# A change to a kernel

A Trainium2 kernel in raw Bass. Each change is traced through the code before it is run; then its result is given, and at the end why.

## The inputs

From the reference program:

~~~python
kernel_name = 'mk_seq_preln_d1_jaxref_r4_ef20d3'
_drawn_inputs = setup_inputs
def setup_inputs(seed: int=0):
    np.random.seed(seed)
    _w = jnp.asarray
    def _L0_attn_setup():
        import jax, jax.numpy as jnp
        import numpy as np
        B, L, DM, ED, N, R, K = (2, 256, 256, 512, 16, 64, 4)
        key = jax.random.key(seed)
        ks = jax.random.split(key, 8)
        s = 0.02
        x = jax.random.normal(ks[0], (B, L, DM), jnp.float32)
        in_proj_w = jax.random.normal(ks[1], (2 * ED, DM), jnp.float32) * s
        conv_w = jax.random.normal(ks[2], (ED, 1, K), jnp.float32) * 0.3
        x_proj_w = jax.random.normal(ks[3], (R + 2 * N, ED), jnp.float32) * s
        dt_proj_w = jax.random.normal(ks[4], (ED, R), jnp.float32) * R ** (-0.5)
        dt_proj_b = jax.random.uniform(ks[5], (ED,), jnp.float32, minval=-4.6, maxval=-2.3)
        A_log = jnp.log(jnp.tile(jnp.arange(1, N + 1, dtype=jnp.float32), (ED, 1)))
        D = jnp.ones((ED,), jnp.float32)
        out_proj_w = jax.random.normal(ks[6], (DM, ED), jnp.float32) * s
        return dict(x=x, in_proj_w=in_proj_w, conv_w=conv_w, x_proj_w=x_proj_w, dt_proj_w=dt_proj_w, dt_proj_b=dt_proj_b, A_log=A_log, D=D, out_proj_w=out_proj_w)
    _L0_attn_in = _L0_attn_setup()
    def _L0_ffn_setup():
        import jax, jax.numpy as jnp
        import numpy as np
        D_MODEL = 256
        EXPERT_DIM = 128
        N_EXPERTS = 8
        TOP_K = 2
        def _sq_relu(h):
            return jnp.square(jax.nn.relu(h))
        key = jax.random.key(seed)
        ks = jax.random.split(key, 6)
        s = 0.02
        x = jax.random.normal(ks[0], (2, 512, D_MODEL), dtype=jnp.float32)
        Ws1 = jax.random.normal(ks[1], (D_MODEL, EXPERT_DIM), dtype=jnp.float32) * s
        Ws2 = jax.random.normal(ks[2], (EXPERT_DIM, D_MODEL), dtype=jnp.float32) * s
        W1 = jax.random.normal(ks[3], (N_EXPERTS, D_MODEL, EXPERT_DIM), dtype=jnp.float32) * s
        W2 = jax.random.normal(ks[4], (N_EXPERTS, EXPERT_DIM, D_MODEL), dtype=jnp.float32) * s
        Wr = jax.random.normal(ks[5], (D_MODEL, N_EXPERTS), dtype=jnp.float32) * s
        return {'x': x, 'Ws1': Ws1, 'Ws2': Ws2, 'W1': W1, 'W2': W2, 'Wr': Wr}
    _L0_ffn_in = _L0_ffn_setup()
    _d = {'L0_attn_x': _L0_attn_in['x'], 'L0_attn_in_proj_w': _L0_attn_in['in_proj_w'], 'L0_attn_conv_w': _L0_attn_in['conv_w'], 'L0_attn_x_proj_w': _L0_attn_in['x_proj_w'], 'L0_attn_dt_proj_w': _L0_attn_in['dt_proj_w'], 'L0_attn_dt_proj_b': _L0_attn_in['dt_proj_b'], 'L0_attn_A_log': _L0_attn_in['A_log'], 'L0_attn_D': _L0_attn_in['D'], 'L0_attn_out_proj_w': _L0_attn_in['out_proj_w'], 'L0_ffn_Ws1': _L0_ffn_in['Ws1'], 'L0_ffn_Ws2': _L0_ffn_in['Ws2'], 'L0_ffn_W1': _L0_ffn_in['W1'], 'L0_ffn_W2': _L0_ffn_in['W2'], 'L0_ffn_Wr': _L0_ffn_in['Wr']}
    _x0 = _d['L0_attn_x']
    _d['L0_attn_x'] = jax.random.normal(jax.random.fold_in(jax.random.key(seed), 1), (8, 1024, 256), dtype=_x0.dtype)
    del _x0
    return _d
def setup_inputs(seed=0):
    import zlib
    import numpy as np
    out = dict(_drawn_inputs(seed))
    spreads = {'L0_attn_D': (1.0, 0.2)}
    factors = {}
    for name, (base, spread) in spreads.items():
        noise = np.random.default_rng([zlib.crc32(name.encode()), seed]).standard_normal(out[name].shape)
        drawn = base * np.exp(spread * noise) if base else spread * noise
        out[name] = jnp.asarray(drawn.astype(out[name].dtype))
    for name, factor in factors.items():
        out[name] = (out[name] * factor).astype(out[name].dtype)
    return out
~~~

## The kernel

This version passes the check below. Parts that the changes do not touch are left out, as marked.

~~~python
from contextlib import ExitStack
import concourse.bass as bass
from concourse import mybir
F32 = mybir.dt.float32
I32 = mybir.dt.int32
ALU = mybir.AluOpType
ACT = mybir.ActivationFunctionType
P = 128
CH = 512
EPS = 1e-5
EXPS = "natural_log_exp_and_others"
BANK_A = {0: [("xp", 1, 0)], 2: [("trc", 2, 1)], 3: [("o", -2, 1)], 4: [("xp", 1, 1)], 7: [("z", 1, 0)],
          8: [("xp", 1, 2)], 12: [("xp", 1, 3)], 16: [("dbc", 1, 0)], 20: [("bt", 1, 0)], 24: [("z", 1, 2)],
          26: [("ut", 1, 0)], 28: [("yt", 0, 0)], 29: [("yt", 0, 1)], 30: [("z", 1, 3)]}
BANK_B = {1: [("trc", 2, 0)], 2: [("o", -2, 0)], 4: [("yt", -1, 3)], 5: [("ut", 0, 1)], 6: [("dt", 0, 2)],
          9: [("ut", 0, 2)], 10: [("res", -1, 0)], 14: [("res", -1, 1)], 16: [("dt", 0, 3)], 19: [("ut", 0, 3)],
          20: [("dt", 1, 0)], 22: [("otr", -1, 0)], 23: [("otr", -1, 1), ("z", 1, 1)], 24: [("hl", -1, 0)],
          26: [("hl", -1, 1)], 28: [("ht", -1, 0)], 29: [("yt", 0, 2)], 30: [("dt", 1, 1)]}
def bank_uses(places, n_chunks, steps, before):
    at = {u: i for i, u in enumerate(before)}
    for c in range(-1, n_chunks + 2):
        for s in range(steps):
            for stage, off, i in places.get(s, ()):
                if 0 <= c + off < n_chunks and (stage, c + off, i) not in at:
                    at[stage, c + off, i] = len(at)
    return at
def mamba_moe(nc, x, in_wT, conv_w, x_wT, dt_wT, dt_b, A_log, D, out_wT, Ws1, Ws2, W1, W2, Wr, out):
    NB, L, DM = x.shape
    ED = out_wT.shape[0]
    N = A_log.shape[1]
    K = conv_w.shape[2]
    R = dt_wT.shape[0]
    F = Ws1.shape[1]
    NE = Wr.shape[1]
    G = ED // P
    KD = DM // P
    TB = CH // P
    HV = L // CH
    NQ = NB * HV
    FX = R + 2 * N
    Q = 2
    RT = 4
    KT = P // RT
    J = CH // P
    NP = N // Q
    S = G * NP
    NR = N // RT
    QC = G * NR
    DR, HR, XR, BR, UR = 6, 5, 6, 8, 2
    assert HV == 2 and KD == 2 and FX == 96 and N == 16 and F == P and G == 4 and S == 32
    x_v = x.rearrange("b (h t p) d -> (b h) p t d", h=HV, p=P)
    out_v = out.rearrange("b (h t p) d -> (b h) p t d", h=HV, p=P)
    c_dram = nc.dram_tensor("c_scratch", (HV, N, CH), F32, kind="Internal").ap()
    x2_dram = nc.dram_tensor("x2_scratch", (NQ, P, KD, CH), F32, kind="Internal").ap()
    a_use = bank_uses(BANK_A, NQ, S, [("trc", 0, 1)])
    b_use = bank_uses(BANK_B, NQ, S, [("trc", 0, 0)])
    def on(c):
        return 0 <= c < NQ
    with ExitStack() as ctx:
        def sb(name, shape, dt=F32):
            return ctx.enter_context(nc.sbuf_tensor(name, shape, dt))
        def pb(name, cols=512):
            return ctx.enter_context(nc.psum_tensor(name, [P, cols], F32))
        def sem(name):
            return ctx.enter_context(nc.semaphore(name))
        w_in = sb("w_in", [P, KD, 2 * ED])
        w_conv = sb("w_conv", [P, G, K])
# ... lines 68 to 89 left out
        xnT = [sb(f"xnT{i}", [P, KD, CH]) for i in range(2)]
        xp = sb("xp", [P, G, K - 1 + CH])
        xc = sb("xc", [P, XR, CH])
        gate = [sb(f"gate{i}", [P, TB, ED]) for i in range(2)]
        dbc = sb("dbc", [FX + 1, CH])
# ... lines 95 to 122 left out
        BX = pb("BX", RT * CH)
        Y = [pb("Y0"), pb("Y1")]
        PA, PB = pb("PA"), pb("PB")
        def x_in(c):
            return x2n if c == 1 else xt
        def bank_of(stage, c, i):
            if (stage, c, i) in a_use:
                return PA, a_use[stage, c, i], s_pa, s_pa_out
            return PB, b_use[stage, c, i], s_pb, s_pb_out
        s_win, s_wt, s_x, s_x1, s_xr = sem("s_win"), sem("s_wt"), sem("s_x"), sem("s_x1"), sem("s_xr")
        s_cst, s_cb, s_x2o, s_out = sem("s_cst"), sem("s_cb"), sem("s_x2o"), sem("s_out")
        s_const, s_ident, s_aneg, s_mask, s_wdt = (sem("s_const"), sem("s_ident"), sem("s_aneg"), sem("s_mask"),
                                                   sem("s_wdt"))
        s_da, s_bx, s_scan, s_hl, s_y0, s_hc, s_y, s_gm = (sem("s_da"), sem("s_bx"), sem("s_scan"), sem("s_hl"),
                                                           sem("s_y0"), sem("s_hc"), sem("s_y"), sem("s_gm"))
        s_pa, s_pa_out, s_pb, s_pb_out = sem("s_pa"), sem("s_pa_out"), sem("s_pb"), sem("s_pb_out")
        s_st, s_mv, s_ve, s_rs, s_neg, s_sh, s_xn = (sem("s_st"), sem("s_mv"), sem("s_ve"), sem("s_rs"),
                                                     sem("s_neg"), sem("s_sh"), sem("s_xn"))
        s_halo, s_xp, s_tap, s_xc, s_gate, s_abs, s_ex, s_ln, s_u, s_xcd, s_bd = (
            sem("s_halo"), sem("s_xp"), sem("s_tap"), sem("s_xc"), sem("s_gate"), sem("s_abs"), sem("s_ex"), sem("s_ln"), sem("s_u"),
            sem("s_xcd"), sem("s_bd"))
        s_res, s_st2, s_mv2, s_ve2, s_rs2, s_neg2, s_sh2, s_xn2 = (
            sem("s_res"), sem("s_st2"), sem("s_mv2"), sem("s_ve2"), sem("s_rs2"), sem("s_neg2"), sem("s_sh2"),
# ... lines 146 to 150 left out
        r_w, r_x, r_acc, r_h, r_re, r_sq, r_y, r_add, r_out = (
            sem("r_w"), sem("r_x"), sem("r_acc"), sem("r_h"), sem("r_re"), sem("r_sq"), sem("r_y"), sem("r_add"),
            sem("r_out"))
        def pe_bx(e, m):
            c, i = divmod(m, QC)
            g, p = divmod(i, NR)
            e.wait_ge(s_scan, RT * m)
            if p == 0:
                _, n, _, out = bank_of("ut", c, g)
                e.wait_ge(out, n + 1)
            if g == 0:
                e.wait_ge(s_bd, NR * c + p + 1)
            for j in range(J):
                for q in range(RT):
                    rows = slice(q * KT, (q + 1) * KT)
                    mm = e.matmul(BX[:, q * CH + j * P:q * CH + (j + 1) * P], uT[rows, g, j, :],
                                  bd[rows, (NR * c + p) % BR, j, :, :].rearrange("p t n -> p (t n)"), start=True,
                                  stop=True, tile_position=(q * KT, 0))
            mm.then_inc(s_bx, 1)
        def pe_skip(e, c, g):
            m = G * c + g
            e.wait_ge(s_gm, max(0, m - 1))
            e.wait_ge(s_xcd, m + 1)
            for t in range(TB):
                mm = e.matmul(Y[m % 2][:, t * P:(t + 1) * P], xc[:, m % XR, t * P:(t + 1) * P], ident[:, :],
                              is_transpose=True, start=(t == 0), stop=False, skip_group_check=True)
            mm.then_inc(s_y0, 1)
        def pe_sum(e, k):
            c, i = divmod(k, S)
            g, p = divmod(i, NP)
            e.wait_ge(s_hc, k + 1)
            for q in range(Q):
# ... lines 183 to 186 left out
            mm.then_inc(s_y, 1)
        def pe_trc(e, c, kk):
            bank, n, done, out = bank_of("trc", c, kk)
            e.wait_ge(s_xn, c + 1)
            e.wait_ge(out, n)
            for t in range(TB):
                mm = e.transpose(bank[:, t * P:(t + 1) * P], x_in(c)[:, t, kk * P:(kk + 1) * P], ident[:, :])
            mm.then_inc(done, 1)
        def pe_xp(e, c, g):
            e.wait_ge(s_pa_out, max(a_use["xp", c, g], a_use["trc", c, 1] + 1))
            if g == 0:
                e.wait_ge(s_pb_out, b_use["trc", c, 0] + 1)
            for kk in range(KD):
                mm = e.matmul(PA[:, :], w_in[:, kk, g * P:(g + 1) * P], xnT[c % 2][:, kk, :], start=(kk == 0),
                              stop=(kk == KD - 1))
            mm.then_inc(s_pa, 1)
        def pe_z(e, c, t):
            bank, n, done, out = bank_of("z", c, t)
            e.wait_ge(out, n)
            for kk in range(KD):
                mm = e.matmul(bank[:, :], xnT[c % 2][:, kk, t * P:(t + 1) * P], w_in[:, kk, ED:2 * ED], start=(kk == 0),
                              stop=(kk == KD - 1))
            mm.then_inc(done, 1)
        def pe_dbc(e, c, part):
            if part == 0:
                e.wait_ge(s_pa_out, a_use["dbc", c, 0])
            for g in (2 * part, 2 * part + 1):
                e.wait_ge(s_xc, G * c + g + 1)
                mm = e.matmul(PA[0:FX, :], w_x[:, g, :], xc[:, (G * c + g) % XR, :], start=(g == 0), stop=(g == G - 1))
            if part:
                mm.then_inc(s_pa, 1)
        def pe_bt(e, c):
            e.wait_ge(s_pa_out, max(a_use["bt", c, 0], a_use["dbc", c, 0] + 1))
            for j in range(J):
                mm = e.transpose(PA[:, j * FX:(j + 1) * FX], dbc[0:FX, j * P:(j + 1) * P], ident[0:FX, 0:FX])
            mm.then_inc(s_pa, 1)
        def pe_dt(e, c, g):
            bank, n, done, out = bank_of("dt", c, g)
            e.wait_ge(out, n)
            e.wait_ge(s_pa_out, a_use["dbc", c, 0] + 1)
            e.matmul(bank[:, :], w_dt[:, g * P:(g + 1) * P],
                     dbc[:, :].rearrange("f (j q t) -> f q j t", j=J, q=RT), start=True, stop=True).then_inc(done, 1)
        def pe_ut(e, c, g):
            bank, n, done, out = bank_of("ut", c, g)
            e.wait_ge(out, n)
            e.wait_ge(s_u, G * c + g + 1)
            for j in range(J):
                mm = e.transpose(bank[:, j * P:(j + 1) * P], u[:, (G * c + g) % UR, j * P:(j + 1) * P], ident[:, :])
            mm.then_inc(done, 1)
        def pe_yt(e, c, g):
            bank, n, done, out = bank_of("yt", c, g)
            e.wait_ge(out, n)
            e.wait_ge(s_gm, G * c + g + 1)
            for t in range(TB):
                mm = e.transpose(bank[:, t * P:(t + 1) * P], gate[c % 2][:, t, g * P:(g + 1) * P], ident[:, :])
            mm.then_inc(done, 1)
# ... lines 243 to 252 left out
        def pe_otr(e, c, kk):
            e.wait_ge(s_pb_out, b_use["otr", c, kk])
            e.wait_ge(s_xn2, c + 1)
            for t in range(TB):
                mm = e.transpose(PB[:, t * P:(t + 1) * P], x2n[:, t, kk * P:(kk + 1) * P], ident[:, :])
            mm.then_inc(s_pb, 1)
        def pe_hidden(e, c, kk):
            e.wait_ge(s_pb_out, max(b_use["hl", c, kk], b_use["otr", c, 1] + 1))
            for t2 in range(2):
                t = 2 * kk + t2
                for k2 in range(KD):
                    mm = e.matmul(PB[:, t2 * (F + NE):(t2 + 1) * (F + NE)], x2T[:, k2, t * P:(t + 1) * P], w_hr[:, k2, :],
                                  start=(k2 == 0), stop=(k2 == KD - 1))
            mm.then_inc(s_pb, 1)
        def pe_htr(e, c):
            e.wait_ge(s_pb_out, b_use["ht", c, 0])
            e.wait_ge(s_relu, 2 * (c + 1))
            for t in range(TB):
                mm = e.transpose(PB[:, t * P:(t + 1) * P], h_tok[:, t, :], ident[:, :])
            mm.then_inc(s_pb, 1)
        def pe_shared(e, c, kk):
            bank, n, done, out = bank_of("o", c, kk)
            e.wait_ge(out, n)
            e.wait_ge(s_pb_out, b_use["ht", c, 0] + 1)
            for t2 in range(2):
                t = 2 * kk + t2
                mm = e.matmul(bank[:, t2 * DM:(t2 + 1) * DM], hT[:, t * P:(t + 1) * P], w_s2[:, :], start=True,
                              stop=True)
            mm.then_inc(done, 1)
        def tensor(e):
            e.wait_ge(s_ident, 1)
            pe_trc(e, 0, 0)
            pe_trc(e, 0, 1)
            e.wait_ge(s_win, 16)
            for c in range(-1, NQ + 2):
                for s in range(S):
                    k = S * c + s
                    if s == 16 and on(c):
                        pe_dt(e, c, 3)
                    if on(c + 1):
                        if s in (0, 4, 8, 12):
                            pe_xp(e, c + 1, s // 4)
                        if s == 7:
                            pe_z(e, c + 1, 0)
                        if c == -1 and s == 16:
                            e.wait_ge(s_wt, 16 * 10)
                            e.wait_ge(s_wdt, 2)
                            e.wait_ge(s_const, 7)
                        if s in (16, 18):
                            pe_dbc(e, c + 1, s // 2 - 8)
                        if s == 20:
                            pe_bt(e, c + 1)
                            pe_dt(e, c + 1, 0)
                        if s == 24:
                            pe_z(e, c + 1, 2)
                        if s == 26:
                            pe_ut(e, c + 1, 0)
# ... lines 310 to 354 left out
            e.wait_ge(s_any, 1)
            e.matmul(PA[0:1, 0:1], any_p[:, :], ones[:, :], start=True, stop=True).then_inc(s_any, 1)
        def act_exp(e, k):
            c, i = divmod(k, S)
            g, p = divmod(i, NP)
            e.wait_ge(s_scan, max(0, Q * (k - DR + 1)))
            if p == 0:
                _, n, _, out = bank_of("dt", c, g)
                e.wait_ge(out, n + 1)
            for q in range(Q):
                n = Q * p + q
                e.activation(da[:, k % DR, q, :], delta[:, g, :], ACT.Exp,
                             scale=a_neg[:, g, n:n + 1]).then_inc(s_da, 1)
        def act_norm(e, c):
            e.wait_ge(s_sh, c + 1)
            for t in range(TB):
                ins = e.activation(x_in(c)[:, t, :], x_in(c)[:, t, :], ACT.Identity, bias=shift[:, t:t + 1], scale=rstd[:, t:t + 1])
            ins.then_inc(s_xn, 1)
        def act_trc(e, c, kk):
            bank, n, done, out = bank_of("trc", c, kk)
            e.wait_ge(done, n + 1)
            if on(c - 2):
                e.wait_ge(s_pa, a_use["z", c - 2, TB - 1] + 1)
            e.activation(xnT[c % 2][:, kk, :], bank[:, :], ACT.Copy).then_inc(out, 1)
        def act_halo(e, c):
            if on(c - 1):
                e.wait_ge(s_xp, G * c)
                e.wait_ge(s_pa_out, a_use["xp", c - 1, G - 1] + 1)
            if c % HV == 0:
                e.activation(xp[:, :, 0:K - 1], halo0[:, :, :], ACT.Copy).then_inc(s_halo, 1)
            else:
                e.activation(xp[:, :, 0:K - 1], xp[:, :, CH:CH + K - 1], ACT.Copy).then_inc(s_halo, 1)
        def act_xp(e, c, g):
            e.wait_ge(s_halo, c + 1)
            e.wait_ge(s_pa, a_use["xp", c, g] + 1)
            e.activation(xp[:, g, K - 1:], PA[:, :], ACT.Copy).then_inc(s_xp, 1)
            e.wait_ge(s_xp, G * c + g + 1)
            e.activation(PA[:, :], PA[:, :], ACT.Copy, scale=w_conv[:, g, K - 1:K]).then_inc(s_tap, 1)
        def act_z(e, c, t):
            bank, n, done, out = bank_of("z", c, t)
            e.wait_ge(done, n + 1)
            if t == 0 and c >= 2:
                e.wait_ge(s_pb, b_use["yt", c - 2, G - 1] + 1)
            e.activation(gate[c % 2][:, t, :], bank[:, :], ACT.Copy).then_inc(out, 1)
        def act_silu_x(e, c):
            e.wait_ge(s_pa_out, a_use["xp", c, G - 1] + 1)
            for g in range(G):
                v = xc[:, (G * c + g) % XR, :]
                e.activation(v, v, ACT.Silu).then_inc(s_xc, 1)
            e.preload_act_table_set(EXPS)
        def act_silu_z(e, c):
            e.wait_ge(s_pb_out, b_use["z", c, 1] + 1)
            e.wait_ge(s_pa_out, a_use["z", c, TB - 1] + 1)
            e.activation(gate[c % 2][:, :, :], gate[c % 2][:, :, :], ACT.Silu).then_inc(s_gate, 1)
            e.preload_act_table_set(EXPS)
        def act_dbc(e, c):
            e.wait_ge(s_pa, a_use["dbc", c, 0] + 1)
            if on(c - 1):
                e.wait_ge(s_pa, a_use["bt", c - 1, 0] + 1)
                e.wait_ge(s_pb, b_use["dt", c - 1, G - 1] + 1)
                e.wait_ge(s_cst, 16 * RT * c)
            e.activation(dbc[0:FX, :].rearrange("f (j q t) -> f q j t", j=J, q=RT),
                         PA[0:FX, :].rearrange("f (q j t) -> f q j t", j=J, q=RT), ACT.Copy).then_inc(s_pa_out, 1)
        def act_softplus(e, c, g):
            m = G * c + g
            v = u[:, m % UR, :]
            bank, n, done, _ = bank_of("dt", c, g)
            e.wait_ge(done, n + 1)
            if m >= UR:
                _, n, done, _ = bank_of("ut", *divmod(m - UR, G))
                e.wait_ge(done, n + 1)
            e.activation(v, bank[:, :], ACT.Abs).then_inc(s_abs, 1)
            e.wait_ge(s_abs, m + 1)
            e.activation(v, v, ACT.Exp, scale=-1.0).then_inc(s_ex, 1)
            e.wait_ge(s_ex, m + 1)
            e.activation(v, v, ACT.Ln, bias=1.0).then_inc(s_ln, 1)
        def act_skip(e, c, g):
            m = G * c + g
            e.wait_ge(s_u, m + 1)
            e.wait_ge(s_pa, a_use["dbc", c, 0] + 1)
            v = xc[:, m % XR, :]
            e.activation(v, v, ACT.Copy, scale=d_skip[:, g:g + 1]).then_inc(s_xcd, 1)
        def act_ut(e, c, g):
            bank, n, done, out = bank_of("ut", c, g)
            e.wait_ge(done, n + 1)
            e.wait_ge(s_bx, max(0, QC * (c - 1) + NR * (g + 1)))
            e.activation(uT[:, g, :, :], bank[:, :].rearrange("p (j e) -> p j e", j=J), ACT.Copy).then_inc(out, 1)
        def act_yt(e, c, g):
            bank, n, done, out = bank_of("yt", c, g)
            e.wait_ge(done, n + 1)
            if on(c - 1):
                e.wait_ge(s_pb, b_use["res", c - 1, 1] + 1)
            e.activation(ygT[:, g, :], bank[:, :], ACT.Copy).then_inc(out, 1)
        def act_norm2(e, c):
            e.wait_ge(s_sh2, c + 1)
            e.wait_ge(s_res, 2 * (c + 1))
            if on(c - 1):
                e.wait_ge(s_pa, a_use["o", c - 1, 1] + 1)
            for t in range(TB):
                ins = e.activation(x2n[:, t, :], x1[:, t, :], ACT.Identity, bias=shift2[:, t:t + 1],
                                   scale=rstd2[:, t:t + 1])
            ins.then_inc(s_xn2, 1)
        def act_otr(e, c, kk):
            e.wait_ge(s_pb, b_use["otr", c, kk] + 1)
            if on(c - 1):
                e.wait_ge(s_pb, b_use["hl", c - 1, 1] + 1)
                e.wait_ge(s_x2o, 16 * c)
            e.activation(x2T[:, kk, :], PB[:, :], ACT.Copy).then_inc(s_pb_out, 1)
        def act_gap(e, c):
            e.wait_ge(s_gap, c + 1)
            e.activation(gap_e[:, :], gap[:, :], ACT.Exp).then_inc(s_ge, 1)
            e.wait_ge(s_ge, c + 1)
            e.activation(den[:, c, :], gap_e[:, :], ACT.Identity, bias=1.0).then_inc(s_den, 1)
        def act_hidden(e, c, kk):
            e.wait_ge(s_pb, b_use["hl", c, kk] + 1)
            e.activation(h_tok[:, 2 * kk:2 * kk + 2, :],
                         PB[:, 0:2 * (F + NE)].rearrange("p (t f) -> p t f", t=2)[:, :, 0:F],
                         ACT.Relu).then_inc(s_relu, 1)
        def act_htr(e, c):
            e.wait_ge(s_pb, b_use["ht", c, 0] + 1)
            e.activation(hT, PB[:, :], ACT.Square).then_inc(s_pb_out, 1)
        def scalar(e):
            e.preload_act_table_set(EXPS)
            e.wait_ge(s_ident, 1)
            act_norm(e, 0)
            act_trc(e, 0, 0)
            act_trc(e, 0, 1)
            e.wait_ge(s_wt, 16 * 10)
            e.activation(a_neg[:, :, :], a_log[:, :, :], ACT.Exp).then_inc(s_aneg, 1)
            e.wait_ge(s_aneg, 1)
            e.activation(a_neg[:, :, :], a_neg[:, :, :], ACT.Copy, scale=-1.0).then_inc(s_aneg, 1)
            e.wait_ge(s_aneg, 2)
            for c in range(-1, NQ + 2):
                for s in range(S):
                    k = S * c + s
                    if on(c + 1):
                        if s == 0:
                            act_halo(e, c + 1)
                        if s in (0, 4, 8, 12):
                            act_xp(e, c + 1, s // 4)
                        if s == 20:
                            act_softplus(e, c + 1, 0)
# ... lines 497 to 544 left out
                            act_htr(e, c - 1)
                        if s == 30:
                            act_gap(e, c - 1)
                    if s == 23 and on(c + 1):
                        act_z(e, c + 1, 1)
                    if s == 27 and on(c + 3):
                        act_norm(e, c + 3)
                    if s == 30 and on(c + 1):
                        act_z(e, c + 1, 3)
                    if s == 0 and c == -1:
                        act_norm(e, 1)
                    if s in (1, 2) and on(c + 2):
                        act_trc(e, c + 2, s - 1)
                    if s == 2 and on(c):
                        act_silu_z(e, c)
        def dve_scan(e, k):
            c, i = divmod(k, S)
            g, p = divmod(i, NP)
            h = c % HV
            e.wait_ge(s_bx, k // 2 + 1)
# ... lines 565 to 567 left out
            for q in range(Q):
                n = Q * p + q
                e.wait_ge(s_da, Q * k + q + 1)
                e.tensor_tensor_scan(hs[:, k % HR, q, :], da[:, k % DR, q, :],
                                     BX[:, :].rearrange("p (t n) -> p n t", n=RT)[:, n % RT, :],
                                     hlast[:, g, n:n + 1] if h else 0.0, ALU.mult, ALU.add).then_inc(s_scan, 1)
        def dve_stats(e, c, half):
            if c:
                e.wait_ge(s_mv, TB * c)
            e.wait_ge(s_x1 if c == 1 else s_x, 16 * max(c, 1) if c != 1 else 16)
            for t in (2 * half, 2 * half + 1):
                e.bn_stats(st[:, t, :], x_in(c)[:, t, :]).then_inc(s_st, 1)
        def dve_aggr(e, c):
            e.wait_ge(s_st, TB * (c + 1))
            e.wait_ge(s_sh, c)
            e.wait_ge(s_neg, c)
            for t in range(TB):
                e.bn_aggr(mv[:, t, :], st[:, t, :]).then_inc(s_mv, 1)
        def dve_tap(e, c, g, kk):
            m = G * c + g
            if kk == 0:
                e.wait_ge(s_tap, (K - 1) * m + 1)
                e.wait_ge(s_xp, m + 1)
            else:
                e.wait_ge(s_tap, (K - 1) * m + kk + 1)
            if kk < K - 2:
                e.scalar_tensor_tensor(out=PA[:, :], in0=xp[:, g, kk:kk + CH], scalar=w_conv[:, g, kk:kk + 1],
                                       in1=PA[:, :], op0=ALU.mult, op1=ALU.add).then_inc(s_tap, 1)
            else:
                e.wait_ge(s_y0, max(0, m - XR + 1))
                e.scalar_tensor_tensor(out=xc[:, m % XR, :], in0=xp[:, g, kk:kk + CH], scalar=w_conv[:, g, kk:kk + 1],
                                       in1=PA[:, :], op0=ALU.mult, op1=ALU.add).then_inc(s_pa_out, 1)
        def dve_stats2(e, c, kk):
            e.wait_ge(s_res, 2 * c + kk + 1)
            for t in (2 * kk, 2 * kk + 1):
                e.bn_stats(st2[:, t, :], x1[:, t, :]).then_inc(s_st2, 1)
        def dve_aggr2(e, c):
            e.wait_ge(s_st2, TB * (c + 1))
            e.wait_ge(s_sh2, c)
            for t in range(TB):
                e.bn_aggr(mv2[:, t, :], st2[:, t, :]).then_inc(s_mv2, 1)
        def dve_delta(e, c, g):
            m = G * c + g
            e.wait_ge(s_ln, m + 1)
            if c:
                e.wait_ge(s_da, Q * (S * (c - 1) + NP * (g + 1)))
                e.wait_ge(s_u, m - G + 1)
            bank, _, _, out = bank_of("dt", c, g)
            e.scalar_tensor_tensor(out=delta[:, g, :], in0=bank[:, :], scalar=0.0, in1=u[:, m % UR, :], op0=ALU.max,
                                   op1=ALU.add).then_inc(out, 1)
        def dve_bd(e, c, p):
            if p == 0:
                e.wait_ge(s_pa, a_use["bt", c, 0] + 1)
            if NR * c + p >= BR:
                cc, pp = divmod(NR * c + p - BR, NR)
                e.wait_ge(s_bx, QC * cc + NR * (G - 1) + pp + 1)
            lo = R + RT * p
            b_p = PA[:, 0:J * FX].rearrange("p (j f) -> p j f", j=J)[:, :, lo:lo + RT]
            e.tensor_tensor(
                bd[:, (NR * c + p) % BR, :, :, :],
                b_p.rearrange("p j (o n) -> p j o n", o=1).broadcast_to([P, J, KT, RT]),
                mask[:, :].rearrange("p (o t w) -> p o t w", o=1, w=1).broadcast_to([P, J, KT, RT]),
                ALU.mult).then_inc(s_bd, 1)
            if p == NR - 1:
                e.wait_ge(s_bd, NR * (c + 1))
                e.nop().then_inc(s_pa_out, 1)
        def dve_gate(e, c, g):
            m = G * c + g
            part = gate[c % 2][:, :, g * P:(g + 1) * P]
            e.wait_ge(s_y, S * c + NP * (g + 1))
            e.wait_ge(s_gate, c + 1)
            e.tensor_tensor(part, part, Y[m % 2][:, :].rearrange("p (t c) -> p t c", t=TB), ALU.mult).then_inc(s_gm, 1)
        def dve_residual(e, c, kk):
            e.wait_ge(s_xr, 16 * (c + 1))
            e.wait_ge(s_pb, b_use["res", c, kk] + 1)
            e.tensor_tensor(x1[:, 2 * kk:2 * kk + 2, :], x1[:, 2 * kk:2 * kk + 2, :],
                            PB[:, :].rearrange("p (t d) -> p t d", t=2), ALU.add).then_inc(s_pb_out, 1)
            e.wait_ge(s_pb_out, b_use["res", c, kk] + 1)
            e.nop().then_inc(s_res, 1)
        def dve_top(e, c, kk):
# ... lines 648 to 654 left out
            e.tensor_tensor(is_top[:, c, 2 * kk:2 * kk + 2, :], lg,
                            top8[:, 2 * kk:2 * kk + 2, 0:1].broadcast_to([P, 2, NE]), ALU.is_ge).then_inc(s_pb_out, 1)
        def dve_prob(e):
            e.wait_ge(s_den, NQ)
            e.wait_ge(s_pb_out, b_use["hl", NQ - 1, 1] + 1)
            e.scalar_tensor_tensor(out=prob[:, :, :, :].rearrange("p q t n -> p (q t) n"),
                                   in0=den[:, :, :].rearrange("p q (t o) -> p (q t) o", o=1).broadcast_to([P, NQ * TB, NE]),
                                   scalar=1.0, in1=is_top[:, :, :, :].rearrange("p q t n -> p (q t) n"), op0=ALU.is_le,
                                   op1=ALU.mult).then_inc(s_prob, 1)
        def dve_shared(e, c, kk):
            bank, n, done, out = bank_of("o", c, kk)
            e.wait_ge(done, n + 1)
            e.wait_ge(s_xn2, c + 1)
            e.tensor_tensor(x1[:, 2 * kk:2 * kk + 2, :], x1[:, 2 * kk:2 * kk + 2, :],
                            bank[:, :].rearrange("p (t d) -> p t d", t=2), ALU.add).then_inc(out, 1)
        def vector(e):
            e.wait_ge(s_ident, 1)
            e.tensor_reduce(mask[:, :], ident[:, :].rearrange("p (q t) -> p t q", q=RT), mybir.AxisListType.X,
                            ALU.add).then_inc(s_mask, 1)
            dve_stats(e, 0, 0)
            dve_stats(e, 0, 1)
            dve_aggr(e, 0)
            dve_stats(e, 1, 0)
            dve_stats(e, 1, 1)
            dve_aggr(e, 1)
            e.wait_ge(s_wt, 16 * 10)
            e.memset(w_dt[R:FX, :], 0.0).then_inc(s_wdt, 1)
            e.memset(dbc[FX:FX + 1, :], 1.0).then_inc(s_wdt, 1)
            e.wait_ge(s_mask, 1)
            for c in range(-1, NQ + 2):
                for s in range(S):
                    k = S * c + s
                    if on(c):
                        dve_scan(e, k)
                    if on(c - 1):
                        if s == 3:
                            dve_gate(e, c - 1, 3)
                    if s == 3 and on(c - 2):
                        dve_shared(e, c - 2, 0)
# ... lines 694 to 751 left out
        def pool_u(e, c, g):
            m = G * c + g
            _, n, _, out = bank_of("dt", c, g)
            e.wait_ge(out, n + 1)
            e.wait_ge(s_xc, m + 1)
            e.tensor_tensor(u[:, m % UR, :].rearrange("p (j q t) -> p q j t", j=J, q=RT),
                            delta[:, g, :].rearrange("p (q j t) -> p q j t", j=J, q=RT),
                            xc[:, m % XR, :].rearrange("p (q j t) -> p q j t", j=J, q=RT), ALU.mult).then_inc(s_u, 1)
        def pool_rstd(e, c):
            e.wait_ge(s_mv, TB * (c + 1))
            e.wait_ge(s_xn, c)
            e.tensor_tensor(ve[:, :], mv[:, :, 1], epsv[:, :], ALU.add).then_inc(s_ve, 1)
            e.tensor_tensor(neg[:, :], mv[:, :, 0], minus[:, :], ALU.mult).then_inc(s_neg, 1)
            e.wait_ge(s_ve, c + 1)
            e.tensor_tensor(rstd[:, :], ve[:, :], mhalf[:, :], ALU.pow).then_inc(s_rs, 1)
            e.wait_ge(s_neg, c + 1)
            e.wait_ge(s_rs, c + 1)
            e.tensor_tensor(shift[:, :], neg[:, :], rstd[:, :], ALU.mult).then_inc(s_sh, 1)
        def pool_rstd2(e, c):
            e.wait_ge(s_mv2, TB * (c + 1))
            e.wait_ge(s_xn2, c)
            e.tensor_tensor(ve2[:, :], mv2[:, :, 1], epsv[:, :], ALU.add).then_inc(s_ve2, 1)
            e.tensor_tensor(neg2[:, :], mv2[:, :, 0], minus[:, :], ALU.mult).then_inc(s_neg2, 1)
            e.wait_ge(s_ve2, c + 1)
            e.tensor_tensor(rstd2[:, :], ve2[:, :], mhalf[:, :], ALU.pow).then_inc(s_rs2, 1)
            e.wait_ge(s_neg2, c + 1)
            e.wait_ge(s_rs2, c + 1)
            e.tensor_tensor(shift2[:, :], neg2[:, :], rstd2[:, :], ALU.mult).then_inc(s_sh2, 1)
        def pool_gap(e, c):
            e.wait_ge(s_max, TB * (c + 1))
            e.wait_ge(s_ge, c)
            e.tensor_tensor(gap[:, :], top8[:, :, 1], top8[:, :, 0], ALU.subtract).then_inc(s_gap, 1)
        def gpsimd(e):
            e.memset(ident[:, :], 0.0).then_inc(s_const, 1)
            e.memset(halo0[:, :, :], 0.0).then_inc(s_const, 1)
            e.memset(mhalf[:, :], -0.5).then_inc(s_const, 1)
            e.memset(minus[:, :], -1.0).then_inc(s_const, 1)
            e.memset(epsv[:, :], EPS).then_inc(s_const, 1)
            e.memset(ones[:, :], 1.0).then_inc(s_const, 1)
            e.wait_ge(s_const, 6)
            e.affine_select(out=ident[:, :], in_=ident[:, :], compare_op=ALU.not_equal, fill=1.0, base=0,
                            pattern=[[-1, P]], channel_multiplier=1).then_inc(s_ident, 1)
            e.wait_ge(s_ident, 1)
            e.nop().then_inc(s_const, 1)
            pool_rstd(e, 0)
            pool_rstd(e, 1)
            for c in range(-1, NQ + 2):
                for s in range(S):
                    k = S * c + s
                    if on(c):
                        pool_times_c(e, k)
                        if s == 7:
                            pool_u(e, c, 2)
                        if s == 17:
                            pool_u(e, c, 3)
                    if on(c + 1):
# ... lines 808 to 815 left out
                    if s == 25 and on(c + 3):
                        pool_rstd(e, c + 3)
        def sp_x(e, c):
            if c >= 2:
                e.wait_ge(s_pb, b_use["trc", c - 1 if c > 2 else 0, 0] + 1)
                e.wait_ge(s_pa, a_use["trc", c - 1 if c > 2 else 0, 1] + 1)
            e.dma_start(x_in(c)[:, :, :], x_v[c]).then_inc(s_x1 if c == 1 else s_x, 16)
        def sp_c(e, c):
            e.wait_ge(s_pa_out, a_use["dbc", c, 0] + 1)
            if c >= 2:
                e.wait_ge(s_cb, 16 * 4 * (c - 1))
            for q in range(RT):
                e.dma_start(c_dram[c % HV].rearrange("n (q j t) -> n q j t", j=J, q=RT)[:, q, :, :],
                            dbc[R + N:FX, :].rearrange("n (j q t) -> n q j t", j=J, q=RT)[:, q, :, :]).then_inc(s_cst, 16)
        def sp_cb(e, c, j):
            e.wait_ge(s_cst, 16 * RT * (c + 1))
            if on(c - 1):
                e.wait_ge(s_hc, S * (c - 1) + NP * (G - 1) + 2 * j + 2)
            if c or j:
                e.wait_ge(s_cb, 16 * (4 * c + j))
            e.dma_start(cb[:, 4 * j:4 * j + 4, :],
                        c_dram[c % HV, 4 * j:4 * j + 4, :].partition_broadcast(P)).then_inc(s_cb, 16)
        def sp_xr(e, c):
            if on(c - 1):
                e.wait_ge(s_out, 16 * c)
            e.dma_start(x1[:, :, :], x_v[c]).then_inc(s_xr, 16)
        def sp_x2(e, c):
            e.wait_ge(s_pb_out, b_use["otr", c, 1] + 1)
            e.dma_start(x2_dram[c], x2T[:, :, :]).then_inc(s_x2o, 16)
        def sp_out(e, c):
            e.wait_ge(s_pb_out, b_use["o", c, 0] + 1)
            e.wait_ge(s_pa_out, a_use["o", c, 1] + 1)
            e.dma_start(out_v[c], x1[:, :, :]).then_inc(s_out, 16)
        def sync(e):
            sp_x(e, 0)
            sp_x(e, 1)
            e.dma_start(w_in[:, :, :], in_wT.rearrange("(k p) e -> p k e", p=P)).then_inc(s_win, 16)
            e.dma_start(w_conv[:, :, :], conv_w.rearrange("(g p) o k -> p g (o k)", p=P)).then_inc(s_wt, 16)
            e.dma_start(a_log[:, :, :], A_log.rearrange("(g p) n -> p g n", p=P)).then_inc(s_wt, 16)
            e.dma_start(w_x[:, :, :], x_wT.rearrange("(g p) f -> p g f", p=P)).then_inc(s_wt, 16)
            e.dma_start(w_dt[0:R, :], dt_wT).then_inc(s_wt, 16)
            e.dma_start(w_dt[FX:FX + 1, :], dt_b.rearrange("(o e) -> o e", o=1)).then_inc(s_wt, 16)
            e.dma_start(d_skip[:, :], D.rearrange("(g p) -> p g", p=P),
                        allow_slow_non_contiguous=True).then_inc(s_wt, 16)
            e.dma_start(w_out[:, :, :], out_wT.rearrange("(g p) d -> p g d", p=P)).then_inc(s_wt, 16)
            e.dma_start(w_hr[:, :, 0:F], Ws1.rearrange("(k p) f -> p k f", p=P)).then_inc(s_wt, 16)
            e.dma_start(w_s2[:, :], Ws2).then_inc(s_wt, 16)
            e.dma_start(w_hr[:, :, F:F + NE], Wr.rearrange("(k p) e -> p k e", p=P)).then_inc(s_wt, 16)
            for c in range(-1, NQ + 2):
                for s in range(S):
                    if s == 1 and on(c):
                        sp_cb(e, c, 3)
                    if s == 3 and on(c + 3):
                        sp_x(e, c + 3)
                    if s == 4 and on(c - 2):
                        sp_out(e, c - 2)
                    if s == 5 and on(c - 1):
                        sp_xr(e, c - 1)
# ... lines 874 to 883 left out
        def routed_sync(e):
            e.wait_ge(s_out, 16 * NQ)
            e.wait_ge(s_x2o, 16 * NQ)
            e.wait_ge(s_hc, S * NQ)
            e.dma_start(wr1, W1.rearrange("e (k p) f -> p e k f", p=P)).then_inc(r_w, 16)
            e.dma_start(wr2, W2.rearrange("e f d -> f e d")).then_inc(r_w, 16)
            for c in range(NQ):
                e.wait_ge(r_h, NE * c)
                e.dma_start(xnT[0][:, :, :], x2_dram[c]).then_inc(r_x, 16)
                e.wait_ge(r_out, 16 * c)
                e.dma_start(x1[:, :, :], out_v[c]).then_inc(r_acc, 16)
# ... lines 895 to 913 left out
        def routed_scalar(e):
            for m in range(NQ * NE):
                e.wait_ge(r_h, m + 1)
                e.wait_ge(r_y, m)
                e.activation(hT[:, :], PA[:, :], ACT.Relu).then_inc(r_re, 1)
                e.wait_ge(r_re, m + 1)
                e.activation(hT[:, :], hT[:, :], ACT.Square).then_inc(r_sq, 1)
# ... lines 921 to 934 left out
        def _(e):
            sync(e)
            e.wait_ge(s_flag, 1)
            some = e.value_load(flag[0:1, 0:1], min_val=0, max_val=1)
            with e.If(some > 0):
                routed_sync(e)
            e.wait_ge(s_out, 16 * NQ)
            e.wait_ge(s_x2o, 16 * NQ)
        @block.gpsimd
        def _(e):
            gpsimd(e)
        @block.vector
        def _(e):
            vector(e)
            e.wait_ge(s_flag, 1)
            some = e.value_load(flag[0:1, 0:1], min_val=0, max_val=1)
            with e.If(some > 0):
                routed_vector(e)
        @block.scalar
        def _(e):
            scalar(e)
            e.wait_ge(s_flag, 1)
            some = e.value_load(flag[0:1, 0:1], min_val=0, max_val=1)
            with e.If(some > 0):
                routed_scalar(e)
        @block.tensor
        def _(e):
            tensor(e)
            e.wait_ge(s_flag, 1)
            some = e.value_load(flag[0:1, 0:1], min_val=0, max_val=1)
            with e.If(some > 0):
                routed_tensor(e)
_INS = [("x", "L0_attn_x", None), ("in_wT", "L0_attn_in_proj_w", (1, 0)), ("conv_w", "L0_attn_conv_w", None),
# ... lines 968 to 971 left out
def kernel(**inputs):
# ... lines 973 to 978 left out
    for name, source, order in _INS:
# ... lines 980 to 982 left out
        args[name] = nc.dram_tensor(f"in_{name}", a.shape, _mybir.dt.from_np(a.dtype), kind="ExternalInput").ap()
    shape = inputs["L0_attn_x"].shape
    out = nc.dram_tensor("out_0", tuple(shape), _mybir.dt.float32, kind="ExternalOutput").ap()
# ... lines 986 to 989 left out
~~~

## The check

Each version is built for the chip and then run in the instruction-level simulator with its race detector on. The run must end, and the outputs must be finite and agree with the reference within bounds. A version can fail by a data race, a semaphore race, a deadlock, NaN or inf, wrong values, a read of memory that it has not written, or a refusal by the build. The simulator fills memory that was never written with NaN and refuses most reads of bytes that still belong to an earlier tile.

## Change 1, to the kernel above

~~~diff
--- before.py
+++ after.py
@@ -18,7 +18,7 @@
           26: [("hl", -1, 1)], 28: [("ht", -1, 0)], 29: [("yt", 0, 2)], 30: [("dt", 1, 1)]}
 def bank_uses(places, n_chunks, steps, before):
     at = {u: i for i, u in enumerate(before)}
-    for c in range(-1, n_chunks + 2):
+    for c in range(n_chunks + 2):
         for s in range(steps):
             for stage, off, i in places.get(s, ()):
                 if 0 <= c + off < n_chunks and (stage, c + off, i) not in at:
@@ -52,8 +52,8 @@
     out_v = out.rearrange("b (h t p) d -> (b h) p t d", h=HV, p=P)
     c_dram = nc.dram_tensor("c_scratch", (HV, N, CH), F32, kind="Internal").ap()
     x2_dram = nc.dram_tensor("x2_scratch", (NQ, P, KD, CH), F32, kind="Internal").ap()
-    a_use = bank_uses(BANK_A, NQ, S, [("trc", 0, 1)])
-    b_use = bank_uses(BANK_B, NQ, S, [("trc", 0, 0)])
+    a_use = bank_uses(BANK_A, NQ, S, [("trc", 0, 1), ("trc", 1, 1), ("dbc", 0, 0), ("bt", 0, 0), ("dt", 0, 1)])
+    b_use = bank_uses(BANK_B, NQ, S, [("trc", 0, 0), ("trc", 1, 0), ("dt", 0, 0), ("ut", 0, 0)])
     def on(c):
         return 0 <= c < NQ
     with ExitStack() as ctx:
@@ -133,6 +133,7 @@
         s_cst, s_cb, s_x2o, s_out = sem("s_cst"), sem("s_cb"), sem("s_x2o"), sem("s_out")
         s_const, s_ident, s_aneg, s_mask, s_wdt = (sem("s_const"), sem("s_ident"), sem("s_aneg"), sem("s_mask"),
                                                    sem("s_wdt"))
+        s_x0, s_xc0, s_z0, s_z0_out = sem("s_x0"), sem("s_xc0"), sem("s_z0"), sem("s_z0_out")
         s_da, s_bx, s_scan, s_hl, s_y0, s_hc, s_y, s_gm = (sem("s_da"), sem("s_bx"), sem("s_scan"), sem("s_hl"),
                                                            sem("s_y0"), sem("s_hc"), sem("s_y"), sem("s_gm"))
         s_pa, s_pa_out, s_pb, s_pb_out = sem("s_pa"), sem("s_pa_out"), sem("s_pb"), sem("s_pb_out")
@@ -170,6 +171,8 @@
         def pe_skip(e, c, g):
             m = G * c + g
             e.wait_ge(s_gm, max(0, m - 1))
+            if m < 2:
+                e.wait_ge(s_z0_out, TB)
             e.wait_ge(s_xcd, m + 1)
             for t in range(TB):
                 mm = e.matmul(Y[m % 2][:, t * P:(t + 1) * P], xc[:, m % XR, t * P:(t + 1) * P], ident[:, :],
@@ -200,6 +203,21 @@
                 mm = e.matmul(PA[:, :], w_in[:, kk, g * P:(g + 1) * P], xnT[c % 2][:, kk, :], start=(kk == 0),
                               stop=(kk == KD - 1))
             mm.then_inc(s_pa, 1)
+        def pe_xp_first(e, g):
+            if g == 0:
+                e.wait_ge(s_pb_out, b_use["trc", 0, 0] + 1)
+                e.wait_ge(s_pa_out, a_use["trc", 0, 1] + 1)
+            for kk in range(KD):
+                mm = e.matmul(BX[:, g * CH:(g + 1) * CH], w_in[:, kk, g * P:(g + 1) * P], xnT[0][:, kk, :],
+                              start=(kk == 0), stop=(kk == KD - 1))
+            mm.then_inc(s_x0, 1)
+        def pe_z_first(e, t):
+            if t >= 2:
+                e.wait_ge(s_z0_out, t - 1)
+            for kk in range(KD):
+                mm = e.matmul(Y[t % 2][:, :], xnT[0][:, kk, t * P:(t + 1) * P], w_in[:, kk, ED:2 * ED], start=(kk == 0),
+                              stop=(kk == KD - 1))
+            mm.then_inc(s_z0, 1)
         def pe_z(e, c, t):
             bank, n, done, out = bank_of("z", c, t)
             e.wait_ge(out, n)
@@ -284,7 +302,25 @@
             pe_trc(e, 0, 0)
             pe_trc(e, 0, 1)
             e.wait_ge(s_win, 16)
-            for c in range(-1, NQ + 2):
+            for g in range(G):
+                pe_xp_first(e, g)
+            pe_trc(e, 1, 0)
+            pe_trc(e, 1, 1)
+            pe_z_first(e, 0)
+            pe_z_first(e, 1)
+            e.wait_ge(s_wt, 16 * 10)
+            e.wait_ge(s_wdt, 2)
+            e.wait_ge(s_const, 7)
+            pe_dbc(e, 0, 0)
+            pe_dbc(e, 0, 1)
+            pe_dt(e, 0, 0)
+            pe_bt(e, 0)
+            pe_z_first(e, 2)
+            pe_ut(e, 0, 0)
+            pe_bx(e, 0)
+            pe_dt(e, 0, 1)
+            pe_z_first(e, 3)
+            for c in range(NQ + 2):
                 for s in range(S):
                     k = S * c + s
                     if s == 16 and on(c):
@@ -294,10 +330,6 @@
                             pe_xp(e, c + 1, s // 4)
                         if s == 7:
                             pe_z(e, c + 1, 0)
-                        if c == -1 and s == 16:
-                            e.wait_ge(s_wt, 16 * 10)
-                            e.wait_ge(s_wdt, 2)
-                            e.wait_ge(s_const, 7)
                         if s in (16, 18):
                             pe_dbc(e, c + 1, s // 2 - 8)
                         if s == 20:
@@ -373,13 +405,18 @@
         def act_trc(e, c, kk):
             bank, n, done, out = bank_of("trc", c, kk)
             e.wait_ge(done, n + 1)
-            if on(c - 2):
+            if c == 2:
+                e.wait_ge(s_z0, TB)
+            elif on(c - 2):
                 e.wait_ge(s_pa, a_use["z", c - 2, TB - 1] + 1)
             e.activation(xnT[c % 2][:, kk, :], bank[:, :], ACT.Copy).then_inc(out, 1)
         def act_halo(e, c):
             if on(c - 1):
                 e.wait_ge(s_xp, G * c)
-                e.wait_ge(s_pa_out, a_use["xp", c - 1, G - 1] + 1)
+                if c == 1:
+                    e.wait_ge(s_xc0, G)
+                else:
+                    e.wait_ge(s_pa_out, a_use["xp", c - 1, G - 1] + 1)
             if c % HV == 0:
                 e.activation(xp[:, :, 0:K - 1], halo0[:, :, :], ACT.Copy).then_inc(s_halo, 1)
             else:
@@ -390,6 +427,19 @@
             e.activation(xp[:, g, K - 1:], PA[:, :], ACT.Copy).then_inc(s_xp, 1)
             e.wait_ge(s_xp, G * c + g + 1)
             e.activation(PA[:, :], PA[:, :], ACT.Copy, scale=w_conv[:, g, K - 1:K]).then_inc(s_tap, 1)
+        def act_xp_first(e, g):
+            bank = BX[:, g * CH:(g + 1) * CH]
+            e.wait_ge(s_halo, 1)
+            e.wait_ge(s_x0, g + 1)
+            e.activation(xp[:, g, K - 1:], bank, ACT.Copy).then_inc(s_xp, 1)
+            e.wait_ge(s_xp, g + 1)
+            e.activation(bank, bank, ACT.Copy, scale=w_conv[:, g, K - 1:K]).then_inc(s_tap, 1)
+        def act_silu_first(e, g):
+            e.wait_ge(s_xc0, g + 1)
+            e.activation(xc[:, g, :], xc[:, g, :], ACT.Silu).then_inc(s_xc, 1)
+        def act_z_first(e, t):
+            e.wait_ge(s_z0, t + 1)
+            e.activation(gate[0][:, t, :], Y[t % 2][:, :], ACT.Copy).then_inc(s_z0_out, 1)
         def act_z(e, c, t):
             bank, n, done, out = bank_of("z", c, t)
             e.wait_ge(done, n + 1)
@@ -403,8 +453,11 @@
                 e.activation(v, v, ACT.Silu).then_inc(s_xc, 1)
             e.preload_act_table_set(EXPS)
         def act_silu_z(e, c):
-            e.wait_ge(s_pb_out, b_use["z", c, 1] + 1)
-            e.wait_ge(s_pa_out, a_use["z", c, TB - 1] + 1)
+            if c == 0:
+                e.wait_ge(s_z0_out, TB)
+            else:
+                e.wait_ge(s_pb_out, b_use["z", c, 1] + 1)
+                e.wait_ge(s_pa_out, a_use["z", c, TB - 1] + 1)
             e.activation(gate[c % 2][:, :, :], gate[c % 2][:, :, :], ACT.Silu).then_inc(s_gate, 1)
             e.preload_act_table_set(EXPS)
         def act_dbc(e, c):
@@ -479,12 +532,40 @@
             act_norm(e, 0)
             act_trc(e, 0, 0)
             act_trc(e, 0, 1)
+            act_norm(e, 1)
             e.wait_ge(s_wt, 16 * 10)
             e.activation(a_neg[:, :, :], a_log[:, :, :], ACT.Exp).then_inc(s_aneg, 1)
             e.wait_ge(s_aneg, 1)
             e.activation(a_neg[:, :, :], a_neg[:, :, :], ACT.Copy, scale=-1.0).then_inc(s_aneg, 1)
             e.wait_ge(s_aneg, 2)
-            for c in range(-1, NQ + 2):
+            act_halo(e, 0)
+            e.preload_act_table(ACT.Silu)
+            act_xp_first(e, 0)
+            act_xp_first(e, 1)
+            act_xp_first(e, 2)
+            act_silu_first(e, 0)
+            act_xp_first(e, 3)
+            act_silu_first(e, 1)
+            act_trc(e, 1, 0)
+            act_trc(e, 1, 1)
+            act_silu_first(e, 2)
+            act_z_first(e, 0)
+            act_silu_first(e, 3)
+            e.preload_act_table_set(EXPS)
+            act_z_first(e, 1)
+            act_dbc(e, 0)
+            act_softplus(e, 0, 0)
+            act_z_first(e, 2)
+            act_exp(e, 0)
+            act_ut(e, 0, 0)
+            act_exp(e, 1)
+            act_softplus(e, 0, 1)
+            act_exp(e, 2)
+            act_z_first(e, 3)
+            act_exp(e, 3)
+            act_norm(e, 2)
+            act_exp(e, 4)
+            for c in range(NQ + 2):
                 for s in range(S):
                     k = S * c + s
                     if on(c + 1):
@@ -551,8 +632,6 @@
                         act_norm(e, c + 3)
                     if s == 30 and on(c + 1):
                         act_z(e, c + 1, 3)
-                    if s == 0 and c == -1:
-                        act_norm(e, 1)
                     if s in (1, 2) and on(c + 2):
                         act_trc(e, c + 2, s - 1)
                     if s == 2 and on(c):
@@ -585,18 +664,19 @@
                 e.bn_aggr(mv[:, t, :], st[:, t, :]).then_inc(s_mv, 1)
         def dve_tap(e, c, g, kk):
             m = G * c + g
+            bank = PA[:, :] if c else BX[:, g * CH:(g + 1) * CH]
             if kk == 0:
                 e.wait_ge(s_tap, (K - 1) * m + 1)
                 e.wait_ge(s_xp, m + 1)
             else:
                 e.wait_ge(s_tap, (K - 1) * m + kk + 1)
             if kk < K - 2:
-                e.scalar_tensor_tensor(out=PA[:, :], in0=xp[:, g, kk:kk + CH], scalar=w_conv[:, g, kk:kk + 1],
-                                       in1=PA[:, :], op0=ALU.mult, op1=ALU.add).then_inc(s_tap, 1)
+                e.scalar_tensor_tensor(out=bank, in0=xp[:, g, kk:kk + CH], scalar=w_conv[:, g, kk:kk + 1],
+                                       in1=bank, op0=ALU.mult, op1=ALU.add).then_inc(s_tap, 1)
             else:
                 e.wait_ge(s_y0, max(0, m - XR + 1))
                 e.scalar_tensor_tensor(out=xc[:, m % XR, :], in0=xp[:, g, kk:kk + CH], scalar=w_conv[:, g, kk:kk + 1],
-                                       in1=PA[:, :], op0=ALU.mult, op1=ALU.add).then_inc(s_pa_out, 1)
+                                       in1=bank, op0=ALU.mult, op1=ALU.add).then_inc(s_pa_out if c else s_xc0, 1)
         def dve_stats2(e, c, kk):
             e.wait_ge(s_res, 2 * c + kk + 1)
             for t in (2 * kk, 2 * kk + 1):
@@ -681,7 +761,18 @@
             e.memset(w_dt[R:FX, :], 0.0).then_inc(s_wdt, 1)
             e.memset(dbc[FX:FX + 1, :], 1.0).then_inc(s_wdt, 1)
             e.wait_ge(s_mask, 1)
-            for c in range(-1, NQ + 2):
+            for g in range(G):
+                for kk in range(K - 1):
+                    dve_tap(e, 0, g, kk)
+            dve_stats(e, 2, 0)
+            dve_stats(e, 2, 1)
+            dve_aggr(e, 2)
+            dve_bd(e, 0, 0)
+            dve_delta(e, 0, 0)
+            for p in range(1, NR):
+                dve_bd(e, 0, p)
+            dve_delta(e, 0, 1)
+            for c in range(NQ + 2):
                 for s in range(S):
                     k = S * c + s
                     if on(c):
@@ -795,7 +886,10 @@
             e.nop().then_inc(s_const, 1)
             pool_rstd(e, 0)
             pool_rstd(e, 1)
-            for c in range(-1, NQ + 2):
+            pool_rstd(e, 2)
+            pool_u(e, 0, 0)
+            pool_u(e, 0, 1)
+            for c in range(NQ + 2):
                 for s in range(S):
                     k = S * c + s
                     if on(c):
@@ -861,7 +955,11 @@
             e.dma_start(w_hr[:, :, 0:F], Ws1.rearrange("(k p) f -> p k f", p=P)).then_inc(s_wt, 16)
             e.dma_start(w_s2[:, :], Ws2).then_inc(s_wt, 16)
             e.dma_start(w_hr[:, :, F:F + NE], Wr.rearrange("(k p) e -> p k e", p=P)).then_inc(s_wt, 16)
-            for c in range(-1, NQ + 2):
+            sp_x(e, 2)
+            sp_c(e, 0)
+            for j in range(3):
+                sp_cb(e, 0, j)
+            for c in range(NQ + 2):
                 for s in range(S):
                     if s == 1 and on(c):
                         sp_cb(e, c, 3)
~~~

### Trace

1. The hunks in order.
 - `bank_uses` starts at c=0. The seed lists grow to A: trc(0,1), trc(1,1), dbc(0,0), bt(0,0), dt(0,1), and B: trc(0,0), trc(1,0), dt(0,0), ut(0,0).
 - New semaphores: s_x0, s_xc0, s_z0, s_z0_out.
 - `pe_skip` gains a wait on s_z0_out for m<2.
 - `pe_xp_first` writes BX bank g. `pe_z_first` writes Y[t%2].
 - The PE prologue replaces trip c=-1, and its s_wt, s_wdt and s_const waits move up.
 - `act_trc`, `act_halo` and `act_silu_z` get cases for chunk 0. `act_xp_first`, `act_silu_first` and `act_z_first` are new.
 - ACT prologue; act_norm(1) moves.
 - `dve_tap` takes its bank from BX when c=0, and its last tap then increments s_xc0.
 - Prologues on DVE, Pool and SP.

2. Bank numbering. On A the numbers are trc(0,1)=0, trc(1,1)=1, dbc=2, bt=3, dt(0,1)=4; on B trc(0,0)=0, trc(1,0)=1, dt(0,0)=2, ut(0,0)=3.
 - PE increments s_pa in the order trc(0,1), trc(1,1), dbc, bt, dt(0,1), giving 1 to 5.
 - It increments s_pb for trc(0,0), trc(1,0), dt(0,0), ut(0,0), giving 1 to 4. Both agree with the tables.
 - The releases on s_pa_out are ACT 1, 2, 3, then the DVE nop of `dve_bd` p=3 for 4, then dve_delta(0,1) for 5. PE waits for each release before the next use, so they are ordered.

3. Missing keys. xp(0,g) and z(0,t) are no longer in either table. `act_halo(1)` waits s_xc0>=4 instead, `act_trc(2)` waits s_z0>=4, and `act_silu_z(0)` waits s_z0_out>=4. `pe_xp(1,0)` uses its own number and trc(1,1). No printed lookup uses a removed key.

4. Does BX get overwritten by pe_bx(0) while taps still read it? pe_bx(0) waits s_pb_out>=4, which act_ut(0,0) raises. That activation is behind act_silu_first(3) on ACT, which waits s_xc0>=4, so all four final taps have finished. ACT's own BX writes precede those taps. This place closes.

5. PSUM layout. BX is 4*512 fp32 columns, four banks, and chunk g takes one whole bank. PE fills bank g before s_x0 reaches g+1, and ACT waits for g+1. PE and ACT therefore work in different banks at one time.

6. Tap semaphore, with K=4. `act_xp_first(g)` ends in a scale that does `then_inc(s_tap, 1)`. DVE taps kk=0 and kk=1 add one each, and kk=2 adds to s_xc0. The intended sequence is three per g: scale, tap 0, tap 1. The waits are `(K - 1) * m + 1` and `(K - 1) * m + kk + 1`.
 - For g=0: tap 0 waits 1, tap 1 waits 2, tap 2 waits 3.
 - For g=1: 4, 5, 6. For g=3: 10, 11, 12.
 
 The question is whether ACT's scale for g=1 is held behind the taps of g=0.

7. In the version before, `pe_xp(c, g+1)` waited s_pa_out for the release of xp(c,g), given by the last tap, because all g shared PA. ACT's next scale needed that matmul, so s_tap was incremented in a single order. The new `pe_xp_first(g)` waits only at g=0, on the two trc releases. `act_xp_first(1)` waits s_halo>=1, s_x0>=2 and s_xp>=2. s_x0 comes from PE and the other two from ACT. None depends on DVE.

8. The ACT prologue issues act_xp_first(0), (1), (2) before act_silu_first(0), the first ACT wait on s_xc0. ACT can therefore add three to s_tap while DVE has added none.
 - Tap(0,1) waits s_tap>=2. This can be met by scale(0) plus tap(0,0), or by scale(0) plus scale(1).
 - Tap(0,2) waits 3, which all three scales can meet with no DVE tap completed.
 - Tap(1,0) waits 4, which three scales plus one tap can meet.

9. Does DVE program order make up for it? Tap(0,0) writes BX[:, 0:512], and tap(0,1) reads it as in1 and writes it again. The Trainium skill's Vector engine page says the DRAIN does not make a same-engine read-after-write safe without a semaphore, so the wait for 2 is what should order the pair. It no longer proves that tap(0,0) is complete. Timing may usually let tap(0,0) finish before scale(1), since ACT has a copy and a scale to run first, but nothing enforces it. This is a fault of order, found in the first group.

10. Last group: act_xp_first(3) follows act_silu_first(0), so it is behind s_xc0>=1, yet it can still run before the taps of g=1 and g=2. The same ambiguity persists there.

11. s_xc0 is incremented only by DVE, s_x0 and s_z0 only by PE, and s_z0_out and s_xp only by ACT. These are single-source counters.

12. z path: pe_z_first(2) waits s_z0_out>=1 and pe_z_first(3) waits 2, so Y[0] and Y[1] have been evacuated. pe_skip for m<2 waits 4. Closed.

13. Deadlock check.
 - pe_dbc needs s_xc up to 4, and ACT reaches act_silu_first(3) after act_z_first(0), whose matmul is ahead of pe_dbc.
 - pe_dt(0,0) and pe_bt need act_dbc. dve_bd(0,0) needs bt; dve_delta(0,0) needs softplus; pool_u(0,0) needs delta.
 - pe_ut then feeds act_ut, which has act_z_first(2) and act_exp(0) ahead of it, both satisfied.
 - pe_dt(0,1) needs s_pa_out>=4 from dve_bd p=3, which needs only bt.
 - dve_stats(2) needs sp_x(2), which waits only for the trc of chunk 0. dve_aggr(2) waits s_sh>=2 from pool_rstd(1), which needs only act_norm(0). No cycle.

14. New early reads: w_conv in the scales and taps is behind s_wt>=160 on both engines. The halo copy follows s_ident, which follows s_const>=6. w_dt and dbc row 96 are behind s_wdt>=2 on PE. All are written in time.

15. The left-out loop lines of tensor, scalar, vector, gpsimd and sync are not used. The deciding lines for s_tap are all printed. The fault is a wait that increments from ACT or from DVE can meet, starting at tap(0,1) with value 2. The data hazard on BX follows from that ambiguity, so a semaphore race ranks first and a data race second. A lenient detector that follows only the observed order would find nothing else here. The forecast is a semaphore race on s_tap.

Verdict before the run: it fails with a semaphore race (chance of passing: 8 in 100).

### Result

The version failed with a semaphore race.

~~~text
SemaphoreRace: Activation (I-9027) increments semaphore 139:s_tap from 3 to 4 and is not ordered after DVE (I-2863)'s wait for it >= 2, which can be met by DVE (I-2861) (incremented it to 2) and also by this update: on hardware the wait may pass after either.
~~~

## Trying a fix

Steps 6 to 9 found this fault. I-9027 adds to `s_tap` from ACT, as a scale in `act_xp_first` does; I-2863's wait for 2, met by I-2861, fits tap(0,1) after tap(0,0). Each later scale has to wait until the previous group's `K - 1` increments have arrived.

~~~diff
--- before.py
+++ after.py
@@ -434,4 +434,5 @@
             e.activation(xp[:, g, K - 1:], bank, ACT.Copy).then_inc(s_xp, 1)
             e.wait_ge(s_xp, g + 1)
+            e.wait_ge(s_tap, (K - 1) * g)
             e.activation(bank, bank, ACT.Copy, scale=w_conv[:, g, K - 1:K]).then_inc(s_tap, 1)
         def act_silu_first(e, g):
~~~

Scale g now follows tap(g-1,1), whose increment makes `s_tap` 3g; the counts again rise as scale, tap 0, tap 1. The wait of tap(g-1,2) for 3g counts the same increments, so scale g is safe there too. All counts stay unchanged. DVE needs only scale g-1 to reach 3g, so no cycle appears. The four BX banks stay in use. The remaining risk is a second fault in the reordered prologue or in left-out loop lines. Chance of passing: 82 in 100.

The patched version passed the check.

The run confirms the cause; the patched version was not run on a chip. The patch cures the race but adds more order than the data needs: scale 2, for example, now waits for tap(1,1), which writes another bank. "has to wait" is too strong: separate counters would serve. "DVE needs only scale g-1" is false: tap(g-1,0) also waits `s_xp` >= g, raised by ACT's earlier copy, so no cycle follows.

## Why change 1 failed

An uncounted increment that could meet a wait in place of one it counted must be ordered after that wait or after the increments it counted; the check's message states the two-way ambiguity. Before the change, `pe_xp`'s wait on `s_pa_out` for the shared PA supplied that order. On a chip the values could be wrong: the Trainium skill's Vector engine page says that the DRAIN alone does not make a same-engine read-after-write safe, and tap(0,1), the very next DVE instruction, reads what tap(0,0) writes.

The trace in hindsight. The forecast of a semaphore race on `s_tap` was right, by the true cause; steps 6 to 9 decided it.

Three side remarks are false as written. Step 7 says of the signals that `act_xp_first(1)` waits for that "None depends on DVE". `s_x0` does, indirectly: its matmul needs the normalised chunk 0, and `pool_rstd(e, 0)` waits for `s_mv` from `dve_aggr(e, 0)`. That work stands before every tap in the DVE stream, so none of the signals depends on a tap and the finding stands. Step 13 says s_sh>=2 comes "from pool_rstd(1), which needs only act_norm(0)". That call also waits `s_mv` >= TB * 2 = 8, which the earlier `dve_aggr(e, 1)` supplies, so the no-cycle finding stands. Step 13 also says that `dve_bd` p=3 "needs only bt". In the DVE stream it stands behind `dve_delta(e, 0, 0)`, which waits for `s_ln` from `act_softplus(e, 0, 0)`. That softplus needs `pe_dt(e, 0, 0)`, which PE issues before `pe_dt(e, 0, 1)`, so this adds no cycle either.

The prologue's deadlock, bank-number and missing-key checks (steps 2, 3, 13) fit the patched version, which passed with that prologue kept. The ambiguity in later groups (step 10) follows from the code; the message names one pair, and the added wait covers every group.

To carry over. When a change removes a wait, as here the release wait of a shared PSUM bank, check whether that wait was also what ordered two engines' increments of one counting semaphore; if so, recount which increments can meet each wait.
